# A change to a kernel

A Trainium2 kernel in raw Bass. Each change is traced through the code before it is run; then its result is given, and at the end why.

## The inputs

The reference program's inputs, by name, type and shape:

~~~text
x: float32 [6250, 256]
src: int32 [106250]
dst: int32 [106250]
node_type_24: int32 [6250]
L0_gnn_emb: float32 [24, 256]
L0_gnn_le_W1: float32 [1024, 512]
L0_gnn_le_b1: float32 [1024]
L0_gnn_ln_g: float32 [1024]
L0_gnn_ln_b: float32 [1024]
L0_gnn_le_W2: float32 [256, 1024]
L0_gnn_le_b2: float32 [256]
L0_gnn_W1: float32 [256, 256]
L0_gnn_al1: float32 [4, 64]
L0_gnn_ar1: float32 [4, 64]
L0_gnn_b1: float32 [256]
L0_gnn_W2: float32 [256, 256]
L0_gnn_al2: float32 [4, 64]
L0_gnn_ar2: float32 [4, 64]
L0_gnn_b2: float32 [256]
L0_ffn_W_fx: float32 [256, 512]
L0_ffn_b_fx: float32 [512]
L0_ffn_W_x: float32 [256, 512]
L0_ffn_b_x: float32 [512]
L0_ffn_W_slice: float32 [64, 64]
L0_ffn_b_slice: float32 [64]
L0_ffn_W_q: float32 [64, 64]
L0_ffn_W_k: float32 [64, 64]
L0_ffn_W_v: float32 [64, 64]
L0_ffn_W_out: float32 [512, 256]
L0_ffn_b_out: float32 [256]
L0_ffn_temperature: float32 [1, 8, 1, 1]
~~~

## The kernel

This version passes the check below. Parts that the changes do not touch are left out, as marked.

~~~python
from contextlib import ExitStack
import concourse.bass as bass
from concourse import mybir
ALU = mybir.AluOpType
ACT = mybir.ActivationFunctionType
AX = mybir.AxisListType
F32 = mybir.dt.float32
BF16 = mybir.dt.bfloat16
I32 = mybir.dt.int32
DVE_ONLY = (mybir.EngineType.DVE,)
ACT_ONLY = (mybir.EngineType.Activation,)
P = 128
N, E, D = 6250, 106250, 256
HEADS, HID = 4, 64
CLASSES = 24
FF = 1024
NT = -(-N // P)
TAIL = N - (NT - 1) * P
TPB = 32
BP = TPB * HEADS
ET = 832
EP = ET * P
NB = ET // TPB
# ... lines 24 to 29 stand in the diff
BIG = 1e30
LN_EPS = 1e-5
SLOPE = 0.2
RING = 4
SH, SD, SG = 8, 64, 64
INNER = SH * SD
class Core:
    def __init__(self, nc, ctx, dram):
        self.nc, self.ctx, self.d = nc, ctx, dram
    def sem(self, name):
        return self.ctx.enter_context(self.nc.semaphore(name))
    def sb(self, name, shape, dt=F32):
        return self.ctx.enter_context(self.nc.sbuf_tensor(name, shape, dt))
def sems(nc, ctx, *names):
# ... lines 44 to 49 stand in the diff
    for j in range(-4, 1):
        step(j, j % 4)
    with eng.Fori(0, (NT - 5) // 4) as k:
        for r in range(1, 5):
            step(4 * k + r, r % 4)
    for j in range(NT - 4, NT):
        step(j, j % 4)
def by_four(eng, step):
    with eng.Fori(0, NT // 4) as k:
        for r in range(4):
            step(4 * k + r, r)
    step(NT - 1, 0)
def bcast_rows(ap, parts, n):
    return bass.AP(ap.tensor, ap.offset, [[0, parts], [1, n]])
def constants_and_weights(c):
    nc, d = c.nc, c.d
    with ExitStack() as ctx:
        def sb(name, shape, dt=F32):
            return ctx.enter_context(nc.sbuf_tensor(name, shape, dt))
# ... lines 69 to 95 left out
        (dst_in, src_in, seq_in, table_in, fold_in, late_in, attn_in, emb_in, pool_done, v_step, p_step, a_step,
         zeroed, equal) = sems(
# ... lines 98 to 110 left out
        with nc.Block(no_gpsimd_drain=True) as block:
# ... lines 112 to 138 left out
            def _(act):
                edges_of(src_i, "src", act, src_in)
                act.wait_ge(pool_done, 2)
                with nc.allow_non_contiguous_dma(reason="short vectors"):
                    for i in range(2):
                        for j, a in enumerate(("al", "ar")):
                            for u in range(2):
                                to = attn[i][u * HID:(u + 1) * HID].rearrange("p k a -> p (k a)")
                                at = HEADS * j + u
                                act.dma_start(to[:, at:at + 11:10], d[f"{a}{i + 1}"].rearrange(
# ... lines 149 to 153 left out
                A(c.base_bc[:, 0:512], pm[2][:], ACT.Copy)
                A(c.base_bc[:, 512:ET], pm[3][:, 0:ET - 512], ACT.Copy).then_inc(a_step, 1)
                act.wait_ge(p_step, pe_at["lasts"])
                A(ends[:, 1:513], pm[4][0:HEADS, :], ACT.Copy)
                A(ends[:, 513:ET + 1], pm[5][0:HEADS, 0:ET - 512], ACT.Copy).then_inc(a_step, 1)
                act.wait_ge(p_step, pe_at["rel0"])
                A(c.rel[:, 0:512], pm[7][:], ACT.Copy).then_inc(a_step, 1)
                act.wait_ge(p_step, pe_at["rel4"])
                A(c.rel[:, 512:ET], pm[1][:, 0:ET - 512], ACT.Copy).then_inc(a_step, 1)
                for k in range(8):
                    act.wait_ge(p_step, pe_at[f"fused{k}"])
                    A(c.fused[:, k, :], pm[4 + k % 2][:, 0:ROW], ACT.Copy).then_inc(a_step, 1)
                act.wait_ge(p_step, pe_at["bias1"])
                A(c.bias1[:], pm[6][:, 0:ROW], ACT.Copy).then_inc(a_step, 1)
            @block.gpsimd
            def _(pool):
# ... lines 170 to 176 left out
                nc.gpsimd.iota(iota_i[:], [[1, P]], base=0, channel_multiplier=0).then_inc(pool_done, 1)
                nc.gpsimd.iota(nid_i[:], [[P, NT + 1]], base=0, channel_multiplier=1).then_inc(pool_done, 1)
                with nc.allow_non_contiguous_dma(reason="short rows"):
# ... lines 180 to 189 left out
                link(G.tensor_tensor(same[:, 1, :], same[:, 0, :], c.single[:], ALU.mult))
                link(G.tensor_scalar(c.go_on[:], same[:, 0, :], -1.0, BIG, ALU.add, ALU.mult))
                link(G.tensor_scalar(c.pass_on[:], same[:, 1, :], -1.0, BIG, ALU.add, ALU.mult))
            @block.vector
            def _(dve):
# ... lines 195 to 206 left out
                link(V.tensor_copy(c.iota[:], iota_i[:]))
# ... lines 208 to 213 left out
                link(V.tensor_reduce(c.is_tile[:], c.ident[:, 0:BP].rearrange("p (t h) -> p t h", h=HEADS), AX.X, ALU.add))
                link(V.tensor_copy(c.to_rows[:].rearrange("p a (b f) -> p (a b) f", b=2),
                                   c.is_head[:].unsqueeze(2).broadcast_to([P, HEADS, HID])))
                link(V.tensor_copy(c.head_parts[:].rearrange("p (t h) -> p t h", h=HEADS),
                                   c.ident[0:HEADS, 0:HEADS].unsqueeze(1).broadcast_to([HEADS, TPB, HEADS])))
# ... lines 219 to 221 left out
                for rows, gs, _ in groups:
                    link(V.tensor_copy(dst_f[0:rows, gs, :], dst_i[0:rows, gs, :]))
                for t, e in ((firsts, 0), (lasts, P - 1)):
                    for rows, gs, cols in groups:
                        n_g = gs.stop - gs.start
                        link(V.tensor_tensor(t[0:rows, gs, 0:cols],
                                             c.ident[0:rows, 0:cols].unsqueeze(1).broadcast_to([rows, n_g, cols]),
                                             dst_f[0:rows, gs, e:e + 1].broadcast_to([rows, n_g, cols]), ALU.mult))
                    v_at["firsts" if e == 0 else "lasts"] = n[0]
                for rows, gs, _ in groups:
                    link(V.tensor_tensor(rel_f[0:rows, gs, :], dst_f[0:rows, gs, :],
                                         dst_f[0:rows, gs, 0:1].broadcast_to([rows, gs.stop - gs.start, P]), ALU.subtract))
                v_at["rel"] = n[0]
                dve.wait_ge(src_in, 16 * 2)
                for rows, gs, _ in groups:
                    link(V.tensor_copy(src_f[0:rows, gs, :], src_i[0:rows, gs, :]))
# ... lines 238 to 246 left out
                for to, e in ((same[:, 0, :], 0), (c.single[:], 1)):
                    V.tensor_tensor(to, c.base_bc[0:HEADS, :], ends[:, e:e + ET], ALU.is_equal).then_inc(equal, 1)
                dve.wait_ge(fold_in, 16 * 11)
                link(V.tensor_copy(le2_bw[:], le2_b[:].unsqueeze(2).broadcast_to([P, 2, P])))
# ... lines 251 to 270 left out
            def _(pe):
# ... lines 272 to 281 left out
                for t, banks, after in ((rel_f, (7, 1), "rel"), (src_f, (6, 0), "src")):
                    pe.wait_ge(v_step, v_at[after])
                    for half in range(2):
                        for g in range(4 * half, min(7, 4 * half + 4)):
                            rows = min(P, ET - g * P)
                            m = T(pm[banks[half]][:, g % 4 * P:g % 4 * P + rows], t[0:rows, g, :], c.ident[0:rows, 0:rows])
# ... lines 288 to 317 left out
def encode(c):
    nc, d = c.nc, c.d
    with ExitStack() as ctx:
        def sb(name, shape, dt=F32):
            return ctx.enter_context(nc.sbuf_tensor(name, shape, dt))
# ... lines 323 to 334 left out
        rows = [sb(f"rows{i}", [P, P], I32) for i in range(2)]
# ... lines 336 to 342 left out
        in_ = sems(nc, ctx, "x_in0", "x_in1")
        stored = sems(nc, ctx, "fe_stored0", "fe_stored1")
        scattered = sems(nc, ctx, "er_scattered0", "er_scattered1")
        found = sems(nc, ctx, "rows_in0", "rows_in1")
        (chain, xn_ready, hot_ready, z_half, xT_done, xT_ready, z_done, var_x, std_x, var_z, std_z, scale_z, zn_ready,
         zT_done, yT_ready, fe_done, fe_ready, tile_ready, start_ready) = sems(
# ... lines 349 to 351 left out
        free_x, counted, zeroed = sems(nc, ctx, "free_x", "counted", "zeroed2")
        with nc.Block(no_gpsimd_drain=True) as block:
            @block.sync
            def _(sp):
# ... lines 356 to 358 left out
                def load(j, q, n=P):
# ... lines 360 to 362 left out
                    sp.dma_start(lab[q][:], at[bass.ds(j * P, P)].unsqueeze(0).broadcast_to([96, P])).then_inc(in_[q], 16)
# ... lines 364 to 385 left out
            def _(pool):
                def fetch(j, q):
                    pool.wait_ge(tile_ready, j + 1)
                    pool.nop(nofuse=True)
                    nc.gpsimd.indirect_dma_start(
                        out=rows[q][:], out_offset=None, in_=d["dst"],
# ... lines 392 to 413 left out
            def _(dve):
                V = nc.vector
                def stats_x(j, q):
                    dve.wait_ge(in_[q], 16 * (2 * (j // 2) + 2) if isinstance(j, int) else (j + 2 - q) * 16)
# ... lines 418 to 429 left out
                def norm_x(j, q):
# ... lines 431 to 434 left out
                    V.tensor_scalar(xn[q][:], x[q][:], s[:, 6:7], s[:, 9:10], ALU.subtract,
                                    ALU.mult).then_inc(xn_ready, 1)
                    dve.wait_ge(xn_ready, j + 1)
                    dve.sem_inc(free_x, 1)
                def norm_z(j, q):
# ... lines 440 to 449 left out
                    V.scalar_tensor_tensor(out=s[:, 26:27], in0=s[:, 22:23], scalar=-1.0, in1=s[:, 25:26],
                                           op0=ALU.mult, op1=ALU.mult).then_inc(scale_z, 1)
                    dve.wait_ge(scale_z, j + 1)
                    V.tensor_scalar(zn[q][:, 0:512], p_z[q][:, 0, :], s[:, 25:26], s[:, 26:27], ALU.mult,
                                    ALU.add).then_inc(zn_ready, 1)
                def edge_start(j, q):
                    if not known_below(j, 2):
                        dve.wait_ge(scattered[q], (j - q) * 8)
                    dve.wait_ge(found[q], 16 * (j // 2 + 1) if isinstance(j, int) else (j + 2 - q) * 8)
                    V.tensor_scalar(junk[:, 0:P], rows[q][:], c.nid[:, bass.ds(j, 1)], 0.0, ALU.is_lt, ALU.add,
                                    accum_out=cnt[q][:]).then_inc(counted, 1)
                    dve.wait_ge(counted, 2 * j + 1)
                    V.scalar_tensor_tensor(out=start_f[q][:], in0=tile_f[q][:], scalar=float(P), in1=cnt[q][:],
                                           op0=ALU.mult, op1=ALU.add).then_inc(counted, 1)
# ... lines 464 to 493 left out
            def _(act):
# ... lines 495 to 499 left out
                def copy_x(j, q):
                    act.wait_ge(xT_done, j + 1)
                    A(xnT[q][:], p_xT[:, 0:D], ACT.Copy).then_inc(xT_ready, 1)
                def mid(j, q):
# ... lines 504 to 507 left out
                    A(zn[q][:, 512:1024], p_z[q][:, 1, :], ACT.Identity, bias=s[:, 26:27],
                      scale=s[:, 25:26]).then_inc(zn_ready, 1)
                def rise(j, q, h):
                    act.wait_ge(zT_done, 2 * j + h + 1)
                    for i in range(4):
                        k = 4 * h + i
                        a = A(yT[q][:, k * P:(k + 1) * P], p_zT[:, h, i * P:(i + 1) * P], ACT.Relu,
                              bias=c.ln_b[:, k:k + 1], scale=c.ln_g[:, k:k + 1])
# ... lines 516 to 592 left out
def edges(c, layer):
    nc, d = c.nc, c.d
    with ExitStack() as ctx:
        def sb(name, shape, dt=F32):
            return ctx.enter_context(nc.sbuf_tensor(f"{name}_{layer}", shape, dt))
        def two(name, shape, dt=F32):
            return [sb(f"{name}{i}", shape, dt) for i in range(2)]
        rows = two("rows", [P, TPB, ROW])
        scaled = sb("scaled", [P, DUOS_HELD, 2, D])
        window = sb("window", [P, DUOS_HELD, 2, P])
        idx_now = two("idx_now", [P, TPB], I32)
        er = two("er_now", [BP, P])
        el = sb("el", [P, BP])
        dst_i = two("dst_i", [BP, P + 2], I32)
        same = sb("same", [BP, P + 1])
        cut = sb("cut", [BP, P + 1])
        in_first = sb("in_first", [BP, P])
        fst = sb("fst", [BP, P])
        e0 = sb("e0", [BP, P])
        full_max = sb("full_max", [BP, P])
        down = sb("down", [BP, P])
        inverse = sb("inverse", [BP, P])
        weight = sb("weight", [BP, P])
        last_max = sb("last_max", [BP, TPB])
        ends = sb("tile_ends", [BP, 2, TPB])
        passed = sb("passed", [HEADS, TPB])
        carried = sb("carried", [HEADS, NB * TPB + 1])
        sums = sb("sums", [HEADS, NB * TPB + 1])
        brought = sb("brought", [HEADS, TPB])
        in_sum = sb("in_sum", [HEADS, TPB])
        spread_junk = sb("spread_junk", [BP, TPB])
        carry = sb("carry", [BP, 1])
        carry_sum = sb("carry_sum", [BP, 1])
        alpha = sb("alpha", [BP, 1])
        fade_t = sb("fade_t", [BP, TPB])
        fades = two("fades", [P, 2, TPB])
        room = rows[1][:].rearrange("p t r -> p (t r)")
        er_at = room[:, 0:EPP * HEADS].rearrange("p (a h) -> p a h", h=HEADS)
        spread = room[:, EPP * HEADS:2 * EPP * HEADS].rearrange("p (h a) -> p h a", h=HEADS)
        first_row = sb("first_row", [P, ROW])
        p_part = [ctx.enter_context(nc.psum_tensor(f"p_part{i}_{layer}", [P, 512], F32)) for i in range(RING)]
        p_e = ctx.enter_context(nc.psum_tensor(f"p_e_{layer}", [P, 512], F32))
        p_carry = ctx.enter_context(nc.psum_tensor(f"p_carry_{layer}", [P, 512], F32))
        p_w = [ctx.enter_context(nc.psum_tensor(f"p_w{i}_{layer}", [P, 512], F32)) for i in range(2)]
        turned_e, e, run_max, node_max = (p_e[0:BP, i * P:(i + 1) * P] for i in range(4))
        run_sum, full_sum, prob, node_sum = turned_e, e, run_max, node_max
        p_fade = p_carry[:, 320:320 + 2 * TPB]
        wt = [p[:, 0:BP] for p in p_w]
        iota = [p[:, 256:256 + P] for p in p_w]
        (idx_ready, prep_by_dve, prep_by_pe, prep_by_act, scaled_ready, mm_done, copied, fixed, cleared) = sems(
            nc, ctx, *(f"{n}_{layer}" for n in ("idx_ready", "prep_by_dve", "prep_by_pe", "prep_by_act", "scaled_ready",
                                                "mm_done", "copied", "fixed", "cleared")))
# ... lines 645 to 650 stand in the diff
            start_i = sb("start_next", [P, NT], I32)
            p_fe = [p_e, p_carry, p_w[0]]
            h_ready, start_ready, fe_done, fe_ready = sems(nc, ctx, "h_ready", "start2_ready", "fe2_done", "fe2_ready")
            stored = sems(nc, ctx, *(f"fe2_stored{i}" for i in range(HELD_FE)))
            scattered = sems(nc, ctx, *(f"er2_scattered{i}" for i in range(HELD_FE)))
        if layer == 1:
            (bias_in,) = sems(nc, ctx, "bias_in")
        else:
            wxT = scaled[0:SD].rearrange("p a u n -> p (a u n)").rearrange("p (h n) -> p h n", h=SH)
            bx_w = window[0:SD].rearrange("p a u n -> p (a u) n")
            wsl = weight[0:SD, 0:SG]
            bx = sb("bx", [SD, SH])
            bsl = sb("bsl", [P, SG])
            temp = sb("temp", [P, SH])
            ones = sb("ones", [P, P])
            slices_in, slice_v, slice_p = sems(nc, ctx, "slices_in", "slice_v", "slice_p")
            SLICE_V = ["bx", "temp", "ones", "inv_temp", "wc0", "wc1", "bias", "wc_bias", "centred"]
            SLICE_P = ["wc0", "wc1", "bias", "centre"]
        DVE_PREP = ["same", "cut", "e0", "leak", "run_max", "node_max", "last_max", "carried", "brought", "carry",
                    "full_max", "down", "run_sum", "node_sum", "ends", "passed", "sums", "in_sum", "carry_sum", "full_sum",
                    "guard", "inverse", "weight", "fade"]
        PE_PREP = ["eT", "last", "bring", "ends", "bring_sum", "turn", "fades"]
        ACT_PREP = ["el", "prob", "fades"]
        def by_dve(b, name):
            return b * len(DVE_PREP) + DVE_PREP.index(name) + 1
        def by_pe(b, name):
            return b * len(PE_PREP) + PE_PREP.index(name) + 1
        def by_act(b, name):
            return b * len(ACT_PREP) + ACT_PREP.index(name) + 1
# ... lines 680 to 685 stand in the diff
                def load(b, q):
                    if not known_below(b, 2):
                        sp.wait_ge(prep_by_dve, by_dve(b - 2, "e0"))
                    ee = d[f"er_edge{layer}"]
                    sp.dma_start(er[q][:], ee.rearrange("h (b t e) -> b t h e", t=TPB, e=P)[bass.ds(b, 1)].rearrange(
                        "b t h e -> (b t) h e")).then_inc(loaded[q], 16)
                    sp.dma_start(dst_i[q][:], d["dst_over"][bass.ds(b * TPB, TPB), :].unsqueeze(1).broadcast_to(
                        [TPB, HEADS, P + 2])).then_inc(loaded[q], 16)
                sp.dma_start(er_at, d[f"er_start{layer}"].rearrange("(p a) h -> p a h", p=P)).then_inc(moved, 16)
                if layer == 1:
                    with nc.allow_non_contiguous_dma(reason="short vectors"):
                        for i in range(2):
                            sp.dma_start(c.gat_b[:, i, :], d[f"b{i + 1}"].rearrange("(k p) -> p k", p=P)).then_inc(bias_in, 16)
                else:
                    with nc.allow_non_contiguous_dma(reason="short vectors"):
                        for t, n in ((wxT, d["W_xT"].rearrange("(h c) n -> c h n", c=SD)), (wsl, d["W_slice"]),
                                     (bx[:], d["b_x"].rearrange("(h c) -> c h", c=SD)),
# ... lines 703 to 706 left out
                for h in range(HEADS):
                    sp.wait_ge(scanned, h + 1)
                    sp.dma_start(d[f"er_edge{layer}"][h].rearrange("(p a) -> p a", p=P), spread[:, h, :]).then_inc(moved, 16)
# ... lines 710 to 715 left out
                if layer == 1:
                    for j in range(NT):
                        sp.wait_ge(fe_ready, j + 1)
                        sp.dma_start(d["table2"][j * P:(j + 1) * P, :], fe[j % HELD_FE][:]).then_inc(stored[j % HELD_FE], 16)
                    for r in range(HELD_FE):
                        sp.wait_ge(stored[r], 16 * len(range(r, NT, HELD_FE)))
            @block.gpsimd
            def _(pool):
                nc.gpsimd.indirect_dma_start(
                    out=first_row[:], out_offset=None, in_=d[f"table{layer}"],
                    in_offset=bass.IndirectOffsetOnAxis(ap=c.first_id[:], axis=0)).then_inc(row_in, 16)
                with pool.Fori(0, PAIRS) as k:
                    for q in range(2):
                        b = 2 * k + q
                        pool.wait_ge(idx_ready, b + 1)
                        for s in range(TPB):
                            if s % 4 == 0:
                                pool.wait_ge(scaled_ready, b * DUOS + s // 2 + 2)
                            pool.nop(nofuse=True)
                            nc.gpsimd.indirect_dma_start(
# ... lines 736 to 741 stand in the diff
                        n = TAIL if j == NT - 1 else P
                        pool.wait_ge(fe_ready, j + 1)
                        pool.nop(nofuse=True)
                        nc.gpsimd.indirect_dma_start(
                            out=d["er_start2"], out_offset=bass.IndirectOffsetOnAxis(ap=start_i[0:n, j:j + 1], axis=0),
                            in_=fe[j % HELD_FE][0:n, D + HEADS:ROW], in_offset=None).then_inc(scattered[j % HELD_FE], 16)
                    for r in range(HELD_FE):
                        pool.wait_ge(scattered[r], 16 * len(range(r, NT, HELD_FE)))
            @block.vector
            def _(dve):
                V = nc.vector
                def features(j):
                    if j >= HELD_FE:
                        dve.wait_ge(stored[j % HELD_FE], 16 * (j // HELD_FE))
                        dve.wait_ge(scattered[j % HELD_FE], 16 * (j // HELD_FE))
                    dve.wait_ge(fe_done, j + 1)
                    V.tensor_copy(fe[j % HELD_FE][:], p_fe[j % 3][:, 0:ROW]).then_inc(fe_ready, 1)
                def slice_weights():
# ... lines 760 to 766 left out
                    step(V.tensor_copy(bx_w, bx[:].unsqueeze(2).broadcast_to([SD, SH, P])))
# ... lines 768 to 772 left out
                    by = c.inv_temp[:].unsqueeze(2).broadcast_to([P, SH, SG])
                    for k in range(2):
                        turned(f"wc{k}")
                        step(V.tensor_tensor(c.wc[:, k, :].rearrange("p (h g) -> p h g", h=SH),
                                             p_part[k][:].rearrange("p (h g) -> p h g", h=SH), by, ALU.mult))
                    cb = c.wc_bias[:].rearrange("p (h g) -> p h g", h=SH)
                    turned("bias")
                    step(V.tensor_tensor(cb, p_part[2][:].rearrange("p (h g) -> p h g", h=SH),
                                         bsl[:].unsqueeze(1).broadcast_to([P, SH, SG]), ALU.add))
                    after("bias")
                    step(V.tensor_tensor(cb, cb, by, ALU.mult))
                    turned("centre")
                    for k in range(2):
                        i = V.scalar_tensor_tensor(out=c.wc[:, k, :], in0=p_part[3][:], scalar=-1.0 / D, in1=c.wc[:, k, :],
                                                   op0=ALU.mult, op1=ALU.add)
# ... lines 788 to 791 left out
                def prep(b, q):
# ... lines 793 to 799 left out
                    def cut_():
                        after("same")
                        V.tensor_scalar(fst[:], in_first[:], -1.0, BIG, ALU.add, ALU.mult)
                        V.tensor_scalar(cut[:], same[:], -1.0, BIG, ALU.add, ALU.mult).then_inc(prep_by_dve, 1)
# ... lines 804 to 806 left out
                    def leak():
                        after("e0")
                        V.scalar_tensor_tensor(out=e, in0=e0[:], scalar=SLOPE, in1=e0[:], op0=ALU.mult,
# ... lines 810 to 818 left out
                    def last():
                        after("node_max")
                        V.tensor_tensor(last_max[:], c.is_tile[:], node_max[:, P - 1:P].broadcast_to([BP, TPB]),
                                        ALU.mult).then_inc(prep_by_dve, 1)
# ... lines 823 to 831 left out
                    def own():
                        dve.wait_ge(prep_by_pe, by_pe(b, "bring"))
                        V.tensor_tensor_reduce(spread_junk[:], p_carry[0:BP, 64:64 + TPB], c.is_tile[:], 1.0, 0.0,
                                               ALU.mult, ALU.add, carry[:]).then_inc(prep_by_dve, 1)
# ... lines 836 to 842 left out
                    def sum_forth():
                        dve.wait_ge(prep_by_act, by_act(b, "prob"))
                        V.tensor_tensor_scan(run_sum, same[:, 0:P], prob, 0.0, ALU.mult,
# ... lines 846 to 850 left out
                    def ends_():
                        V.tensor_tensor(ends[:, 0, :], c.is_tile[:], run_sum[:, P - 1:P].broadcast_to([BP, TPB]), ALU.mult)
                        V.tensor_scalar(ends[:, 1, :], c.is_tile[:], alpha[:], None, ALU.mult).then_inc(prep_by_dve, 1)
                    def pass_sums():
                        dve.wait_ge(prep_by_pe, by_pe(b, "ends"))
                        V.tensor_tensor(passed[:], p_carry[0:HEADS, 128 + TPB:128 + 2 * TPB],
                                        c.single[:, bass.ds(b * TPB, TPB)], ALU.mult).then_inc(prep_by_dve, 1)
                    def carry_sums():
                        after("passed")
                        V.tensor_tensor_scan(sums[:, bass.ds(b * TPB + 1, TPB)], passed[:], p_carry[0:HEADS, 128:128 + TPB],
                                             sums[:, bass.ds(b * TPB, 1)], ALU.mult, ALU.add).then_inc(prep_by_dve, 1)
                    def bring_sums():
                        after("sums")
                        V.tensor_tensor(in_sum[:], p_carry[0:HEADS, 128 + TPB:128 + 2 * TPB],
                                        sums[:, bass.ds(b * TPB, TPB)], ALU.mult).then_inc(prep_by_dve, 1)
                    def own_sum():
                        dve.wait_ge(prep_by_pe, by_pe(b, "bring_sum"))
                        V.tensor_tensor_reduce(spread_junk[:], p_carry[0:BP, 256:256 + TPB], c.is_tile[:], 1.0, 0.0,
                                               ALU.mult, ALU.add, carry_sum[:]).then_inc(prep_by_dve, 1)
                    def sum_full():
                        after("carry_sum")
                        V.scalar_tensor_tensor(out=full_sum, in0=in_first[:], scalar=carry_sum[:], in1=node_sum,
                                               op0=ALU.mult, op1=ALU.add).then_inc(prep_by_dve, 1)
                    def guard():
                        after("full_sum")
                        V.tensor_scalar(full_sum, full_sum, 1e-9, None, ALU.max).then_inc(prep_by_dve, 1)
                    def invert():
                        after("guard")
                        V.reciprocal(inverse[:], full_sum).then_inc(prep_by_dve, 1)
                    def weigh():
                        after("inverse")
                        V.tensor_tensor(weight[:], prob, inverse[:], ALU.mult).then_inc(prep_by_dve, 1)
                    def fade():
                        V.tensor_scalar(fade_t[:], c.is_tile[:], carry_sum[:], inverse[:, 0:1], ALU.mult,
                                        ALU.mult).then_inc(prep_by_dve, 1)
                    return {0: [same_], 1: [cut_], 13: [add, leak], 14: [forth, back], 15: [last], 17: [carries, bring],
                            18: [own, full], 19: [shift], 21: [sum_forth], 22: [sum_back, ends_],
                            24: [pass_sums, carry_sums, bring_sums], 26: [own_sum, sum_full, guard],
# ... lines 889 to 895 stand in the diff
                                    rows[q][:, 2 * p:2 * p + 2, 0:D].rearrange("p u (h f) -> p u h f", h=HEADS),
                                    wt[q][:, 2 * HEADS * p:2 * HEADS * (p + 1)].rearrange("p (u h) -> p u h", h=HEADS).unsqueeze(
                                        3).broadcast_to([P, 2, HEADS, HID]), ALU.mult).then_inc(scaled_ready, 1)
                def fix(i, q, s, at):
                    dve.wait_ge(copied, i + RING + 1)
                    dve.wait_ge(fixed, i + RING)
                    for a in range(2):
                        col = c.acc[:, a, bass.ds(at, 1)]
                        o = V.scalar_tensor_tensor(out=col, in0=col, scalar=fades[q][:, a, s:s + 1],
                                                   in1=p_part[s % RING][:, a * P:a * P + 1], op0=ALU.mult, op1=ALU.add)
                    o.then_inc(fixed, 1)
                def bases(i, n):
                    return nc.values_load_multi_w_load_instructions(
                        c.base[0:1, bass.ds(i, n)], engines=DVE_ONLY, min_val=0, max_val=N,
                        skip_runtime_bounds_check_because="a node's number")[1]
                def batch(b, q, ahead, more=False):
                    steps = prep(b + 1, 1 - q) if ahead else {}
                    if more:
                        dve.wait_ge(gathered[q], (b + 2 - q) * 8 * TPB)
                        index(b + 2, q)
                    for p in range(DUOS):
                        k = b * DUOS + p
                        old = 2 * k - 2
                        if p == 0:
                            if not known_below(b, 1):
                                at = bases(old, 2)
                        elif p % 4 == 1:
                            at = bases(old, 8 if p + 4 <= DUOS else 2 * (DUOS - p))
                        to = (q, p + 1) if p + 1 < DUOS else (1 - q, 0)
                        of = (q, 2 * p - 2) if p > 0 else (1 - q, TPB - 2)
# ... lines 926 to 933 stand in the diff
                            step()
# ... lines 935 to 941 stand in the diff
                            step()
                        if layer == 1 and not ahead:
                            for j in FEATURES_AT.get(2 * p - 2, []) + FEATURES_AT.get(2 * p - 1, []):
                                features(j)
                    if not ahead:
                        at = bases(ET - 2, 2)
                        fix(ET - 2, q, TPB - 2, at[0])
                        fix(ET - 1, q, TPB - 1, at[1])
                        if layer == 1:
                            for t in range(TPB - 2, TPB + 1):
                                for j in FEATURES_AT[t]:
                                    features(j)
                index(0, 0)
                dve.wait_ge(moved, 16)
                dve.wait_ge(row_in, 16)
                for h in range(HEADS):
                    V.tensor_tensor_scan(spread[:, h, :], c.not_start[:], er_at[:, :, h],
                                         first_row[:, D + HEADS + h:D + HEADS + h + 1],
                                         ALU.mult, ALU.add).then_inc(scanned, 1)
                if layer == 1:
                    V.memset(c.acc[:], 0.0).then_inc(cleared, 1)
                for i in range(2):
                    V.tensor_copy(iota[i], c.iota[:]).then_inc(cleared, 1)
                V.memset(sums[:, 0:1], 0.0).then_inc(cleared, 1)
                V.memset(carried[:, 0:1], -BIG).then_inc(cleared, 1)
                if layer == 1:
                    V.tensor_copy(start_i[:], c.start[:]).then_inc(start_ready, 1)
                dve.wait_ge(cleared, 5 if layer == 1 else 4)
# ... lines 970 to 972 left out
                if layer == 2:
# ... lines 974 to 977 left out
                make_window(0, 0, 0, 1)
                dve.wait_ge(prep_by_act, by_act(0, "fades"))
                scale(0, 0)
# ... lines 981 to 985 left out
                batch(NB - 2, 0, True)
                batch(NB - 1, 1, False)
            @block.scalar
            def _(act):
                A = nc.scalar.activation
                def rectify(m):
                    act.wait_ge(bias_in, 16 * 2)
                    act.wait_ge(fixed, min(ET, complete_after(4 * m + 3)) + RING)
                    o, w = NODE_CHUNKS[m]
                    for a in range(2):
                        i = A(c.acc[:, a, o:o + w], c.acc[:, a, o:o + w], ACT.Relu, bias=c.gat_b[:, 0, a:a + 1])
                    i.then_inc(h_ready, 1)
                def prep(b, q):
                    def pick():
                        act.wait_ge(gathered[q], (b + 2 - q) * 8 * TPB)
                        A(el[:].rearrange("p (t h) -> p t h", h=HEADS), rows[q][:, :, D:D + HEADS],
                          ACT.Copy).then_inc(prep_by_act, 1)
                    def probs():
                        act.wait_ge(prep_by_dve, by_dve(b, "down"))
                        A(alpha[:], full_max[:, 0:1], ACT.Exp, bias=carry[:], scale=-1.0)
# ... lines 1006 to 1011 stand in the diff
                def batch(b, q, ahead):
                    steps = prep(b + 1, 1 - q) if ahead else {}
                    for s in range(TPB):
                        i = b * TPB + s
                        if s % 8 == 0:
                            at = nc.values_load_multi_w_load_instructions(
                                c.base[0:1, bass.ds(i, 8)], engines=ACT_ONLY, min_val=0, max_val=N,
                                skip_runtime_bounds_check_because="a node's number")[1]
                        act.wait_ge(mm_done, i + HELD + 1)
                        act.wait_ge(copied, i + RING)
                        A(c.acc[:, :, bass.ds(at[s % 8] + 1, P - 1)],
                          p_part[s % RING][:, 0:2 * P].rearrange("p (a n) -> p a n", a=2)[:, :, 1:P],
                          ACT.Copy).then_inc(copied, 1)
                        if s in steps:
                            steps[s]()
                        if layer == 1 and not ahead:
# ... lines 1028 to 1030 left out
                act.wait_ge(cleared, 5 if layer == 1 else 4)
# ... lines 1032 to 1036 left out
                batch(NB - 2, 0, True)
                batch(NB - 1, 1, False)
                if layer == 1:
# ... lines 1040 to 1042 left out
            def _(pe):
# ... lines 1044 to 1058 left out
                def features(j):
                    pe.wait_ge(h_ready, j // 4 + 1)
                    if j < 3:
                        pe.wait_ge(prep_by_act, by_act(NB - 1, "fades"))
# ... lines 1063 to 1068 left out
                def prep(b, q):
                    def eT():
                        pe.wait_ge(prep_by_act, by_act(b, "el"))
# ... lines 1072 to 1078 left out
                    def bring():
                        pe.wait_ge(prep_by_dve, by_dve(b, "brought"))
                        pe.nop(nofuse=True)
                        M(p_carry[0:BP, 64:64 + TPB], c.head_parts[:], brought[:], start=True,
# ... lines 1083 to 1088 left out
                    def bring_sum():
                        pe.wait_ge(prep_by_dve, by_dve(b, "in_sum"))
                        pe.nop(nofuse=True)
                        M(p_carry[0:BP, 256:256 + TPB], c.head_parts[:], in_sum[:], start=True,
                          stop=True).then_inc(prep_by_pe, 1)
                    def turn():
                        pe.wait_ge(prep_by_dve, by_dve(b, "weight"))
                        pe.nop(nofuse=True)
                        T(wt[q], weight[:], c.ident[:]).then_inc(prep_by_pe, 1)
                    def fades_():
                        pe.wait_ge(prep_by_dve, by_dve(b, "fade"))
                        pe.nop(nofuse=True)
                        for a in range(2):
                            m = M(p_fade[:, a * TPB:(a + 1) * TPB], c.to_rows[:, a, :], fade_t[:], start=True, stop=True)
                        m.then_inc(prep_by_pe, 1)
                    return {13: eT, 15: last, 17: bring, 22: ends_, 24: bring_sum, 27: turn, 28: fades_}
                def batch(b, q, ahead):
                    steps = prep(b + 1, 1 - q) if ahead else {}
                    for s in range(TPB):
# ... lines 1108 to 1113 stand in the diff
                        for a in range(2):
                            m = M(p_part[s % RING][:, a * P:(a + 1) * P], scaled[:, at, s % 2, a * P:(a + 1) * P],
                                  window[:, at, s % 2, :], start=True, stop=True)
                        m.then_inc(mm_done, 1)
                        if s in steps:
                            steps[s]()
                        if layer == 1 and not ahead:
                            for j in FEATURES_AT.get(s, ()):
                                features(j)
                pe.sem_inc(mm_done, HELD)
                pe.sem_inc(scaled_ready, 2 * DUOS)
                if layer == 2:
                    slice_weights()
                for _, step in sorted(prep(0, 0).items()):
                    step()
                with pe.Fori(0, PAIRS - 1) as k:
                    batch(2 * k, 0, True)
                    batch(2 * k + 1, 1, True)
                batch(NB - 2, 0, True)
                batch(NB - 1, 1, False)
                if layer == 1:
# ... lines 1135 to 1139 left out
def slice_sums(c, swT, std, tables, p_sum, bank):
    nc, d = c.nc, c.d
    with ExitStack() as ctx:
        def sb(name, shape):
            return ctx.enter_context(nc.sbuf_tensor(name, shape, F32))
        def two(name, shape):
            return [sb(f"{name}{i}", shape) for i in range(2)]
        x = [sb(f"jx{i}", [P, D]) for i in range(4)]
        xm = sb("xm", [P, XM, D + 2])
        st = two("jst", [P, 6])
        rstd = sb("rstd", [P, NT])
        x2T = two("x2T", [P, 2, P])
        logit = two("logit", [P, SH, SG])
        top = two("top", [P, SH])
        low = two("low", [P, SH, SG])
        ex = two("ex", [P, SH, SG])
        total = two("total", [P, SH])
        inv = two("sinv", [P, SH])
        scale = two("sscale", [P, SH])
        sw = two("sw", [P, INNER])
        p_h, p_xT, p_l, p_t = bank
        x_in = sems(nc, ctx, *(f"jx_in{i}" for i in range(4)))
        x2_out = sems(nc, ctx, *(f"x2_out{i}" for i in range(XM)))
        (h_ready, h_turned, x2_ready, stat, var_ready, std_ready, rstd_ready, x2_turned, x2T_ready, l_done, logit_ready,
         top_ready, low_ready, ex_ready, total_ready, inv_ready, scale_ready, sw_ready, sum_done, sw_turned, swT_ready) = sems(
# ... lines 1165 to 1167 left out
        def wide(v):
            return v.unsqueeze(2).broadcast_to([P, SH, SG])
# ... lines 1170 to 1177 left out
        with nc.Block(no_gpsimd_drain=True) as block:
# ... lines 1179 to 1200 left out
            def _(dve):
# ... lines 1202 to 1217 left out
                def soften(j):
# ... lines 1219 to 1223 left out
                    V.scalar_tensor_tensor(out=logit[q][:].rearrange("p h g -> p (h g)"), in0=p_l[:],
                                           scalar=rstd[:, j:j + 1], in1=c.wc_bias[:], op0=ALU.mult,
# ... lines 1226 to 1228 left out
                def sums(j):
# ... lines 1230 to 1237 left out
                    V.tensor_scalar(scale[q][:], inv[q][:], rstd[:, j:j + 1], None, ALU.mult).then_inc(scale_ready, 1)
# ... lines 1239 to 1248 left out
            def _(pool):
                def weigh(j):
# ... lines 1251 to 1254 left out
                    nc.gpsimd.tensor_tensor(sw[q][:].rearrange("p (h g) -> p h g", h=SH), ex[q][:], wide(scale[q][:]),
                                            ALU.mult).then_inc(sw_ready, 1)
# ... lines 1257 to 1268 left out
            def _(act):
# ... lines 1270 to 1281 left out
                def copy_x(j):
# ... lines 1283 to 1286 left out
                    A(x2T[q][:].rearrange("p k n -> p (k n)"), p_xT[:, 0:D], ACT.Copy).then_inc(x2T_ready, 1)
                def keep(j):
                    act.wait_ge(sw_turned, j + 1)
                    A(swT[:, :, j * P:(j + 1) * P], p_t[:].rearrange("p (k n) -> p k n", k=4),
                      ACT.Copy).then_inc(swT_ready, 1)
# ... lines 1292 to 1353 left out
class SliceTables:
    def __init__(self, nc, ctx, acc):
# ... lines 1356 to 1360 left out
        (self.in_room,) = sems(nc, ctx, "slice_tables_in")
    def load(self, sp, d):
        for k in range(2):
            sp.dma_start(self.wfx[:, k, :], d["W_fx"][k * P:(k + 1) * P, :]).then_inc(self.in_room, 16)
        sp.dma_start(self.bfx, d["b_fx"].unsqueeze(0)).then_inc(self.in_room, 16)
# ... lines 1366 to 1378 left out
def attention_and_output(c, swT, std, tables, p_sum, bank):
    nc, d = c.nc, c.d
    with ExitStack() as ctx:
        def sb(name, shape, dt=F32):
            return ctx.enter_context(nc.sbuf_tensor(name, shape, dt))
# ... lines 1384 to 1403 left out
        v_step, p_step, a_step, cleared, xb_ready, y_done, y_ready = sems(
            nc, ctx, "a_v", "a_p", "a_a", "a_cleared", "xb_ready", "y_done", "y_ready")
        loaded = sems(nc, ctx, *(f"x2_in{i}" for i in range(4)))
        stored = sems(nc, ctx, "y_stored0", "y_stored1")
# ... lines 1408 to 1431 left out
        with nc.Block(no_gpsimd_drain=True) as block:
# ... lines 1433 to 1442 left out
            def _(dve):
# ... lines 1444 to 1456 left out
                step(V.tensor_tensor(part[:], shift[:, :, 1], inv[:], ALU.mult))
                step(V.scalar_tensor_tensor(out=drop[:], in0=shift[:, :, 0], scalar=-1.0, in1=inv[:], op0=ALU.mult,
                                            op1=ALU.mult))
                for s in range(2):
                    step(V.tensor_scalar(mean[:, s, :], p_sum[s][:, 0:D], shift[:, s, 0:1], inv[:, s:s + 1], ALU.subtract,
                                         ALU.mult))
# ... lines 1463 to 1468 left out
                for i, (half, n) in enumerate(((a, "a"), (b, "b"))):
# ... lines 1470 to 1473 left out
                    step(V.tensor_tensor(heads(lg[:, half]), heads(lg_at[i][0:SG, 0:HALF]),
                                         top[:, these].unsqueeze(2).broadcast_to([SG, 4, SG]), ALU.subtract))
# ... lines 1476 to 1490 left out
                for s in (0, 2):
                    dve.wait_ge(p_step, pp(f"vp{s}"))
                    step(V.tensor_scalar(vp[:, s, :], vp_at[s][:, 0:D], itot[:, s:s + 1], None, ALU.mult))
                for j in range(NT):
# ... lines 1495 to 1498 left out
                    V.scalar_tensor_tensor(out=y[j % 2][:], in0=p_y[j % 2][:, 0:D], scalar=std[:, j:j + 1],
                                           in1=xb[j % 2][:], op0=ALU.mult, op1=ALU.add).then_inc(y_ready, 1)
            @block.scalar
            def _(act):
# ... lines 1503 to 1506 left out
                step(A(qkT[:], bank[3][0:SD, 0:2 * SD], ACT.Copy))
                act.wait_ge(p_step, pp("qk"))
                step(A(qk[:], bank[3][0:SD, 2 * SD:3 * SD], ACT.Copy))
                act.wait_ge(v_step, dv("drop"))
                step(A(mean[:, 2, :], p_sum[2][:, 0:D], ACT.Identity, bias=drop[:, 2:3], scale=inv[:, 2:3]))
                act.wait_ge(p_step, pp("share"))
                step(A(share[:], bank[2][0:1, :], ACT.Copy))
                step(A(mean[:, 3, :], p_sum[3][:, 0:D], ACT.Identity, bias=drop[:, 3:4], scale=inv[:, 3:4]))
                act.wait_ge(p_step, pp("meanT"))
                step(A(meanT[:, 1, :], bank[1][:], ACT.Copy))
                act.wait_ge(p_step, pp("tokT_b"))
                step(A(tokT[:, b], tok_at[1][0:SD, 0:HALF], ACT.Copy))
                act.wait_ge(p_step, pp("uT_b"))
                step(A(uT[:, b], u_at[1][0:SD, 0:HALF], ACT.Copy))
                for half, n in ((a, "a"), (b, "b")):
                    act.wait_ge(v_step, dv(f"low_{n}"))
                    step(A(ex[:, half], lg[:, half], ACT.Exp, scale=float(SD) ** -0.5))
                act.wait_ge(p_step, pp("v"))
                step(A(v[:], p_sum[2][0:SG, :], ACT.Copy))
                act.wait_ge(p_step, pp("exT_b"))
                step(A(exT[:, b], exT_at[1][0:SG, 0:HALF], ACT.Copy))
                act.wait_ge(cleared, 1)
                act.wait_ge(p_step, pp("oT_b"))
                for u in range(2):
                    i = A(pairs[u * SG:(u + 1) * SG, 2:4, u * SG:(u + 1) * SG],
                          twos(o_at[1][0:SD, 0:HALF])[:, :, u, :], ACT.Copy)
                step(i)
                act.wait_ge(v_step, dv("itot"))
                for s in (1, 3):
                    act.wait_ge(p_step, pp(f"vp{s}"))
                    step(A(vp[:, s, :], vp_at[s][:, 0:D], ACT.Identity, scale=itot[:, s:s + 1]))
# ... lines 1538 to 1641 left out
def build(nc, dram):
    with ExitStack() as ctx:
# ... lines 1644 to 1647 left out
        c.iota = c.sb("iota", [P, P])
# ... lines 1649 to 1656 left out
        with ExitStack() as gnn:
# ... lines 1658 to 1669 left out
            c.head_parts = c.sb("head_parts", [HEADS, BP])
# ... lines 1671 to 1725 left out
~~~

## The check

Each version is built for the chip and then run in the instruction-level simulator with its race detector on. The run must end, and the outputs must be finite and agree with the reference within bounds. A version can fail by a data race, a semaphore race, a deadlock, NaN or inf, wrong values, a read of memory that it has not written, or a refusal by the build. The simulator fills memory that was never written with NaN and refuses most reads of bytes that still belong to an earlier tile.

## Change 1, to the kernel above

~~~diff
--- before.py
+++ after.py
@@ -24,6 +24,7 @@
 PAIRS = NB // 2
 DUOS = TPB // 2
 DUOS_HELD = 4
+POOL_FROM = 8
 EPP = EP // P
 ROW = D + 2 * HEADS
 NW = NT * P + P
@@ -44,6 +45,8 @@
     return [ctx.enter_context(nc.semaphore(n)) for n in names]
 def known_below(j, n):
     return isinstance(j, int) and j < n
+def known(j, n):
+    return isinstance(j, int) and j == n
 def a_tile(j):
     return not isinstance(j, int) or 0 <= j < NT
 def staggered(eng, step):
@@ -645,6 +648,9 @@
         moved, row_in, scanned = sems(nc, ctx, *(f"{n}_{layer}" for n in ("er_moved", "row_in", "scanned")))
         gathered = sems(nc, ctx, *(f"gathered{i}_{layer}" for i in range(2)))
         loaded = sems(nc, ctx, *(f"batch_in{i}_{layer}" for i in range(2)))
+        if layer == 2:
+            (pool_scaled,) = sems(nc, ctx, "pool_scaled")
+            wt_kept = two("wt_kept", [P, BP])
         HELD_FE = 6
         if layer == 1:
             fe = [sb(f"fe_next{i}", [P, ROW]) for i in range(HELD_FE)]
@@ -680,6 +686,12 @@
         def slot(q, p):
             return (q * DUOS + p) % DUOS_HELD
         HELD = 2 * DUOS_HELD
+        def by_pool(b, p):
+            if layer == 1:
+                return False
+            return known(b, NB - 2) and p >= POOL_FROM or known(b, NB - 1)
+        def pool_scales(b, p):
+            return p - POOL_FROM + 1 + (DUOS if known(b, NB - 1) else 0)
         with nc.Block(no_gpsimd_drain=True) as block:
             @block.sync
             def _(sp):
@@ -736,6 +748,19 @@
                                 out=rows[q][:, s, :], out_offset=None, in_=d[f"table{layer}"],
                                 in_offset=bass.IndirectOffsetOnAxis(ap=idx_now[q][:, s:s + 1], axis=0)
                             ).then_inc(gathered[q], 16)
+                if layer == 2:
+                    for b in (NB - 2, NB - 1):
+                        q = b % 2
+                        for p in range(DUOS):
+                            if not by_pool(b, p):
+                                continue
+                            pool.wait_ge(prep_by_act, by_act(b, "fades"))
+                            pool.wait_ge(mm_done, 2 * (b * DUOS + p) + 2)
+                            nc.gpsimd.tensor_tensor(
+                                scaled[:, slot(q, p)].rearrange("p u (h f) -> p u h f", h=HEADS),
+                                rows[q][:, 2 * p:2 * p + 2, 0:D].rearrange("p u (h f) -> p u h f", h=HEADS),
+                                wt_kept[q][:, 2 * HEADS * p:2 * HEADS * (p + 1)].rearrange("p (u h) -> p u h", h=HEADS).unsqueeze(
+                                    3).broadcast_to([P, 2, HEADS, HID]), ALU.mult).then_inc(pool_scaled, 1)
                 if layer == 1:
                     pool.wait_ge(start_ready, 1)
                     for j in range(NT):
@@ -889,7 +914,7 @@
                             27: [invert, weigh, fade]}
                 def make_window(k, q, p, by):
                     dve.wait_ge(mm_done, 2 * k + 2)
-                    V.tensor_tensor(window[:, slot(q, p)], iota[by].unsqueeze(1).broadcast_to([P, 2, P]),
+                    return V.tensor_tensor(window[:, slot(q, p)], iota[by].unsqueeze(1).broadcast_to([P, 2, P]),
                                     c.rel[:, bass.ds(2 * k, 2)].unsqueeze(2).broadcast_to([P, 2, P]), ALU.is_equal)
                 def scale(q, p):
                     V.tensor_tensor(scaled[:, slot(q, p)].rearrange("p u (h f) -> p u h f", h=HEADS),
@@ -926,8 +951,11 @@
                         scales = ahead or p + 1 < DUOS
                         fixes = p > 0 or not known_below(b, 1)
                         u = 2 * ((p - 1) % 4) if p > 0 else 0
+                        next_b, next_p = (b, p + 1) if p + 1 < DUOS else (b + 1, 0)
                         if scales:
-                            make_window(k + 1, *to, q)
+                            w = make_window(k + 1, *to, q)
+                            if by_pool(next_b, next_p):
+                                w.then_inc(scaled_ready, 1)
                         if fixes:
                             fix(old, *of, at[u])
                         for step in steps.get(2 * p, ()):
@@ -935,7 +963,8 @@
                         if scales:
                             if p + 1 == DUOS:
                                 dve.wait_ge(prep_by_act, by_act(b + 1, "fades"))
-                            scale(*to)
+                            if not by_pool(next_b, next_p):
+                                scale(*to)
                         if fixes:
                             fix(old + 1, of[0], of[1] + 1, at[u + 1])
                         for step in steps.get(2 * p + 1, ()):
@@ -1006,6 +1035,8 @@
                         A(prob, down[:], ACT.Exp).then_inc(prep_by_act, 1)
                     def copy_fades():
                         act.wait_ge(prep_by_pe, by_pe(b, "fades"))
+                        if layer == 2:
+                            A(wt_kept[q][:], wt[q], ACT.Copy)
                         A(fades[q][:].rearrange("p a t -> p (a t)"), p_fade,
                           ACT.Copy).then_inc(prep_by_act, 1)
                     return {12: pick, 19: probs, 29: copy_fades}
@@ -1108,6 +1139,8 @@
                         i = b * TPB + s
                         if s % 2 == 0:
                             pe.wait_ge(scaled_ready, b * DUOS + s // 2 + 1 + 2 * DUOS)
+                            if by_pool(b, s // 2):
+                                pe.wait_ge(pool_scaled, pool_scales(b, s // 2))
                         pe.wait_ge(copied, i + 1)
                         pe.wait_ge(fixed, i + 1)
                         at = slot(q, s // 2)
~~~

### Trace

1. The diff, hunk by hunk.
   - `POOL_FROM = 8`: a constant.
   - `known(j, n)`: true only for a Python int equal to `n`.
   - Layer 2 gains the semaphore `pool_scaled` and SBUF buffers `wt_kept0/1`, [128, 128] F32.
   - `by_pool` and `pool_scales`: which duos Pool scales, and the count each one reaches.
   - Pool gains a loop after the gathers: waits on `prep_by_act` and `mm_done`, a `tensor_tensor` into `scaled`, an increment of `pool_scaled`.
   - `make_window` returns its instruction. In DVE `batch` the window of a Pool duo increments `scaled_ready` and `scale(*to)` is skipped.
   - ACT `copy_fades` copies `wt[q]` (bank `p_w[q]`) into `wt_kept[q]` in layer 2.
   - PE waits on `pool_scaled` for Pool duos.

2. Which duos move, and do the engines agree? NB = 832/32 = 26, DUOS = 16, PAIRS = 13. Pool visits b = 24 with p = 8..15, then b = 25 with p = 0..15, which is 24 instructions. PE runs `Fori(0, PAIRS - 1)` with a symbolic b up to 23, then `batch(NB - 2...)` and `batch(NB - 1...)` with ints 24 and 25, so `known` holds there alone. DVE ends with the same two int calls. In DVE batch 24, p = 7 gives the next duo (24, 8), the first moved one. At p = 15 it gives (25, 0), moved. In batch 25, p = 0..14 give (25, 1)..(25, 15). At symbolic b = 23, p = 15, the next duo (24, 0) is not moved, and `known` on a symbolic value is False, the same answer. The sets match.

3. Counts of `pool_scaled`. `pool_scales(24, 8)` = 1 and (24, 15) = 8; (25, 0) = 0 - 8 + 1 + 16 = 9 and (25, 15) = 24. Pool emits in that order, one increment each. Only Pool increments this semaphore and PE waits for every value.

4. Counts of `scaled_ready`. PE waits for `b * DUOS + s // 2 + 1 + 2 * DUOS`: at (24, 8) that is 384 + 8 + 1 + 32 = 425. PE's initial 32, plus 392 scales through (24, 7), plus the window of (24, 8), make 425. At (25, 15) the need is 448, and 32 + 416 = 448. Each duo still yields exactly one DVE increment, on the window or on the scale. Can the window's increment overtake that of the previous scale? Both are attached to DVE instructions, and the Trainium skill's PSUM page gives VectorE a strict FIFO with engine-attached updates firing on completion. The window being read is itself the instruction that signals.

5. Is the slot free when Pool writes it? `slot(q, p)` is p % 4, since q * 16 is a multiple of 4. For (24, 8), Pool waits for `mm_done` at 2 * 392 + 2 = 786. Minus the initial HELD = 8 this is 778 matmul groups, indices 0..777. Slot 0 was last used by (24, 4), indices 776 and 777. For (25, 0) the wait is 802, so 794 groups, ending with index 793 of (24, 12), slot 0 again. For (25, 15): 832 - 8 = 824 groups, ending at 823 of (25, 11). DVE's older write of the slot is ordered through PE, which waited on `scaled_ready` before those matmuls.

6. Are the `rows[q]` data present? Pool itself started the gathers, but issue is not completion, and Pool has no wait on `gathered`. It waits for `by_act(b, "fades")`. ACT's `pick` for that batch waits `gathered[q]` for `(b + 2 - q) * 8 * TPB`: for b = 24, 26 * 256 = 6656 = 13 gather batches * 32 * 16. For b = 25, q = 1, it is the same 6656. The full total is demanded before `el`, which precedes `fades` on ACT. No gather follows into either buffer.

7. Who writes `wt_kept`? `A(wt_kept[q][:], wt[q], ACT.Copy)` precedes the fades copy whose increment Pool awaits. It carries no increment itself. Does the later one cover it? The PSUM page names ScalarE's queue strict FIFO too, so the later completion follows the earlier. `wt_kept[0]` gets batch 24 during batch 23 and is not written again; `wt_kept[1]` gets batch 25 during batch 24 and is the last. Pool reads neither before its own wait, so overwriting cannot occur.

8. Does the new ACT read of `p_w[q]` collide with another engine? A bank also holds `iota[q]` at columns 256..383. In DVE batch b, `make_window(k + 1, *to, q)` reads bank `p_w[q]`, and `scale` reads `wt[q]` for p < 15. ACT meanwhile prepares b + 1 and reads bank `p_w[1 - q]`. DVE touches that bank only at p = 15's scale or in batch b + 1's windows and scales, all after `dve.wait_ge(prep_by_act, by_act(b + 1, "fades"))`, which the diff keeps outside the new condition. PE's `turn` into that bank precedes PE's fades increment, which ACT awaits. PE's next `turn` there needs `weight` of b + 3 from DVE, which comes after DVE's wait on ACT. For batch 0, `make_window(0, 0, 0, 1)` reads bank 1 while ACT reads bank 0. The bank alternation holds.

9. Can a cycle of waits form? Pool's last gather group, b = 25 and s = 28, needs `scaled_ready` 400 + 14 + 2 = 416 = 32 + 384, the scales through batch 23, all DVE's. So Pool leaves its gather loop without any Pool scale. ACT reaches fades(25) at s = 29 of batch 24, after needing `mm_done` for index 797, duo (24, 14). Pool does (24, 14) and (24, 15) first, with `mm_done` waits only through (24, 11), and only then waits for fades(25). PE issues fades(25) at s = 28, needing DVE's `fade` at step 27, p = 13. DVE's window there, for (24, 14), needs matmuls only through (24, 10). Everything points backward.

10. Does skipping the scale drop an ordering for `fix` or the PSUM ring? PE may start duo (24, 8) before `fix(old)`, but each matmul still waits `copied` and `fixed` at i + 1, so `p_part[s % 4]` is guarded separately. The new `pool_scaled` wait sits before these two, blocking the queue in order.

11. Operands. Pool's three operands are all SBUF: `scaled`, `rows`, `wt_kept`. The PSUM page forbids GpSimd access to `wt`, and the copy avoids it. Shapes are [128, 2, 4, 64] on all sides, the weights broadcast over 64 with step 0, the pattern DVE used. ACT's copy is [128, 128] to [128, 128] fp32.

12. Space and the end of the block. The growth is 1024 bytes per partition in layer 2 only. Layer 1 has `fe` at 6 * 264 * 4 = 6336 bytes and `start_i` at 196 more; layer 2's printed extras are 32 + 256 + 32 + 512 = 832, then 1856 with the copies. The full total cannot be formed from the printed lines. With `no_gpsimd_drain=True`, could Pool still be running at the exit? PE waits for 24 before its last matmuls, so every Pool write has landed.

13. Weighing. No step leaves an open fault. The riskiest new access is Pool's read of `rows[q]` without a `gathered` wait of its own; `act.wait_ge(gathered[q], (b + 2 - q) * 8 * TPB)`, carried by `by_act(b, "fades")`, closes it. Next is ACT's read of `p_w`, closed by the alternation and DVE's retained wait. What remains is hidden builder limits. The forecast is that the version passes.

Verdict before the run: it passes the check (chance of passing: 88 in 100).

### Result

The version passed the check. It also gave the right result on a Trainium2 chip.

## Why change 1 passed

A near version read memory that it had not written, or went out of bounds:

~~~text
RuntimeError: Attempt to read data for sbuf tensor wt_kept0_2 (id: 173) accessed memory that's potentially conflicting with
  - fe_next0_1 (line 600, 
~~~

From that version to this one:

~~~diff
--- before.py
+++ after.py
@@ -1036,5 +1036,5 @@
                     def copy_fades():
                         act.wait_ge(prep_by_pe, by_pe(b, "fades"))
-                        if by_pool(b, DUOS - 1):
+                        if layer == 2:
                             A(wt_kept[q][:], wt[q], ACT.Copy)
                         A(fades[q][:].rearrange("p a t -> p (a t)"), p_fade,
~~~

The weak point is `wt_kept[0]` for batch 24. NB is 26, and ACT prepares batch b + 1 inside batch b. The copy for batch 24 is therefore traced in batch 23, the last `2 * k + 1` of the loop, where the batch number is symbolic. `known` demands `isinstance(j, int)`, so `by_pool` is False there, although Pool's own loop has the Python int 24 and reads `wt_kept[0]` for p = 8 to 15.

The passing version guards `A(wt_kept[q][:], wt[q], ACT.Copy)` with `if layer == 2:`. That emits the copy in every batch, the loop's included. It stands before the fades copy whose increment Pool awaits through `by_act(b, "fades")`.

The near version guarded it with `if by_pool(b, DUOS - 1):`. That emits only the copy for batch 25, into `wt_kept[1]`, so `wt_kept[0]` has no writer. The message names `wt_kept0_2` and the earlier owner of its bytes, `fe_next0_1` from layer 1. It does not name the reader; likely it is Pool's `tensor_tensor` for (24, 8). The rule on stale bytes comes from the check and the message, while the missing writer follows from the code.

The trace in hindsight. The forecast was right. Step 7 decided it: "`wt_kept[0]` gets batch 24 during batch 23" is the fact that the near version lacks. It did not spell out that batch 23 is traced with a symbolic number and that only `layer == 2` lets the copy through, though step 2 had noted that `known` is False there. Step 13 ranked the read of `rows[q]` as riskier than this one. Recounted: 425 and 448 in step 4, 786, 802 and 832 in step 5, 6656 in step 6, 416 and 797 in step 9. The result settles step 12's open space total and step 13's doubt about builder limits.

To carry over. When work for the last batches moves to another engine and its operand is copied one batch ahead, check that the guard on the copy is also true where that copy is traced. A test on a Python int fails inside a loop with a symbolic index, even for the trip whose value matches.
